# A change to a kernel

A Trainium2 kernel in Tile for eight cores. Each change is traced through the code before it is run; then its result is given, and at the end why.

## The inputs

From the reference program:

~~~python
kernel_name = 'mk_audio_tower_d1_tok_audfeat2048_r4_64c16b'
~~~

The reference program's inputs, by name, type and shape, before any split over the cores:

~~~text
x: bfloat16 [64, 96, 512]
L0_attn_Wq: bfloat16 [2048, 512]
L0_attn_Wk: bfloat16 [512, 512]
L0_attn_Wv: bfloat16 [512, 512]
L0_attn_Wo: bfloat16 [512, 2048]
L0_attn_qn_w: bfloat16 [128]
L0_attn_kn_w: bfloat16 [128]
L0_ffn_w1: bfloat16 [1408, 512]
L0_ffn_w2: bfloat16 [1408, 512]
L0_ffn_w3: bfloat16 [512, 1408]
~~~

## The kernel

This version passes the check below.

~~~python
import numpy as np
import concourse.tile as tile
from concourse import mybir
F32 = mybir.dt.float32
BF = mybir.dt.bfloat16
F16 = mybir.dt.float16
I32 = mybir.dt.int32
AF = mybir.ActivationFunctionType
OP = mybir.AluOpType
AX = mybir.AxisListType
GRP = [list(range(8))]
R8 = ("core_a", "core_b", "hbm")
def input_shard_spec():
    return {
        "x": (R8, None, None),
        "L0_attn_Wq": (R8, None),
        "L0_attn_Wk": (("core_a", "core_b"), "hbm"),
        "L0_attn_Wv": (R8, None),
        "L0_attn_Wo": (None, R8),
        "L0_ffn_w1": ("hbm", ("core_a", "core_b")),
        "L0_ffn_w2": ("hbm", ("core_a", "core_b")),
        "L0_ffn_w3": (R8, None),
    }
def _rope_tab():
    inv = 1.0 / 10000.0 ** (np.arange(0, 128, 2, dtype=np.float32) / 128)
    f = (np.arange(32, dtype=np.float32)[None, :] * inv[:, None]).astype(np.float32)
    c, s = np.cos(f), np.sin(f)
    m = np.zeros((128, 32, 2), np.float32)
    m[0:64, :, 0], m[0:64, :, 1] = c, s
    m[64:128, :, 0], m[64:128, :, 1] = -s, c
    return m
FL = {
    "ab1": "D", "ab2": "A", "cx00": "D", "cx01": "A", "cx02": "A", "cx03": "A", "cx10": "A", "cx11": "A", "cx12": "D",
    "cx13": "A", "dk0": "P", "dk1": "D", "kr0": "D", "kr1": "D", "mf0": "A", "mf1": "A", "mf2": "D", "my00": "A",
    "my01": "A", "my10": "A", "my11": "A", "pb0": "D", "pb1": "D", "prk0": "A", "prk1": "A", "pt0": "D", "pt1": "A",
    "qa0": "D", "qa1": "D", "qa2": "D", "qb0": "P", "qb1": "P", "qb2": "D", "qc0": "D", "qc1": "P", "qc2": "D",
    "qr00": "D", "qr01": "D", "qr02": "A", "qr03": "A", "qr04": "A", "qr05": "D", "qr10": "A", "qr11": "A", "qr12": "A",
    "qr13": "A", "qr14": "A", "qr15": "A", "sc0": "P", "sc1": "D", "u00": "A", "u01": "A", "u02": "A", "u03": "A",
    "u04": "A", "u10": "A", "u11": "D", "u12": "A", "u13": "A", "u14": "A", "vv0": "D", "vv1": "A",
}
def kernel(tc, ins, outs):
    import ml_dtypes
    nc = tc.nc
    bf = ml_dtypes.bfloat16
    rope_d = nc.inline_tensor(_rope_tab().reshape(128, 64).astype(np.float16), name="ropec")
    ident_np = np.zeros((128, 256), np.float32)
    ident_np[:, 0:128] = np.eye(128)
    ident_np[:, 128:256] = 2 * np.eye(128)
    ident_d = nc.inline_tensor(ident_np.astype(bf), name="identc")
    mk = np.zeros((32, 640), np.float32)
    for t in range(32):
        mk[t, t:128:32] = 1.0
        for r in range(16):
            mk[t, 128 + 32 * r + t + 1 : 128 + 32 * r + 32] = -3.0e38
    mask_d = nc.inline_tensor(mk.astype(bf), name="maskc")
    bo = np.zeros((128, 4), np.float32)
    for b in range(4):
        bo[32 * b : 32 * b + 32, b] = 1.0
    bo_d = nc.inline_tensor(bo.astype(bf), name="blkones")
    x = ins["x"]
    out = outs[0]
    from contextlib import ExitStack
    with ExitStack() as es:
        cp = es.enter_context(tc.sbuf_pool(name="cp", bufs=1))
        wk = es.enter_context(tc.sbuf_pool(name="wk", bufs=2))
        psS = es.enter_context(tc.psum_pool(name="psS", bufs=2))
        psG = es.enter_context(tc.psum_pool(name="psG", bufs=2))
        def bigps(name, dt=F32, n=512):
            return psS.tile([128, 2, n], dt, name=name, tag="S")
        def psA(shape, name, dt=F32):
            return psG.tile(shape, dt, name=name, tag="GA")
        def psB(shape, name, dt=F32):
            return psG.tile(shape, dt, name=name, tag="GB")
        PS = (psA, psB)
        wu = cp.tile([128, 1], F32, name="wu")
        nc.vector.memset(wu[:], 0.0)
        wu2 = cp.tile([128, 1], F32, name="wu2")
        nc.scalar.activation(wu2[:], wu[:], AF.Exp)
        ident = cp.tile([128, 2, 128], BF, name="ident")
        mask = cp.tile([32, 640], BF, name="mask")
        bones = cp.tile([128, 4], BF, name="bones")
        rtab = cp.tile([128, 32, 2], F16, name="rtab")
        rdiag = cp.tile([128, 64], F16, name="rdiag")
        rope = cp.tile([128, 32, 2, 64], F16, name="rope")
        ropev = rope[:].rearrange("p t a f -> p t (a f)")
        ones = cp.tile([128, 128], BF, name="ones")
        nc.vector.memset(ones[:], 1.0)
        onesf = cp.tile([128, 128], F32, name="onesf")
        nc.vector.memset(onesf[:], 1.0)
        om = cp.tile([128, 128], BF, name="om")
        nc.vector.memset(om[:], 1.0 / 512)
        nhalf = cp.tile([128, 16], F32, name="nhalf")
        nc.vector.memset(nhalf[:], -0.5)
        vT = cp.tile([128, 4, 8, 33], BF, name="vT")
        nc.vector.memset(vT[:, :, :, 32:33], 1.0)
        pg = cp.tile([128, 4], F32, name="pg")
        nc.vector.memset(pg[:], 0.0)
        xt = cp.tile([128, 2, 3, 512], BF, name="xt")
        xq, xk, xv = xt[:, :, 0, :], xt[:, :, 1, :], xt[:, :, 2, :]
        wqn = cp.tile([128, 2, 512], BF, name="wqn", tag="wq")
        wkn = cp.tile([128, 256], BF, name="wkn")
        wvn = cp.tile([64, 512], BF, name="wvn")
        w12n = cp.tile([88, 2, 8, 128], BF, name="w12n")
        won = cp.tile([128, 4, 256], BF, name="won", tag="wo")
        nw = cp.tile([128, 2], BF, name="nw")
        def ldx(b, eng):
            g, i = divmod(b, 4)
            eng.dma_start(out=xt[32 * i : 32 * i + 32, g], in_=x[b].rearrange("(w c) t -> c w t", w=3))
        ldx(0, nc.sync)
        ldx(1, nc.scalar)
        for b in range(2, 8):
            ldx(b, nc.sync)
        nc.scalar.dma_start(out=wqn[:], in_=ins["L0_attn_Wq"].rearrange("(a p) f -> p a f", p=128))
        nc.scalar.dma_start(out=ident[:], in_=ident_d[:, :].rearrange("p (a f) -> p a f", a=2))
        nc.scalar.dma_start(out=wkn[:], in_=ins["L0_attn_Wk"][:, :])
        nc.scalar.dma_start(out=wvn[:], in_=ins["L0_attn_Wv"][:, :])
        nc.sync.dma_start(out=bones[:], in_=bo_d[:, :])
        nc.sync.dma_start(out=won[:], in_=ins["L0_attn_Wo"].rearrange("(a p) f -> p a f", p=128))
        nc.sync.dma_start(out=rtab[:], in_=rope_d[:, :].rearrange("p (t a) -> p t a", a=2))
        nc.sync.dma_start(out=nw[:, 0:1], in_=ins["L0_attn_qn_w"].rearrange("(p o) -> p o", o=1))
        nc.sync.dma_start(out=nw[:, 1:2], in_=ins["L0_attn_kn_w"].rearrange("(p o) -> p o", o=1))
        nc.sync.dma_start(out=mask[:], in_=mask_d[:, :])
        I = ident[:, 0, :]
        I2 = ident[:, 1, :]
        Ih = cp.tile([128, 128], F16, name="Ih")
        nw1 = cp.tile([128, 2], F32, name="nw1")
        mA = cp.tile([128, 1536], BF, name="mA", tag="mA")
        eA = cp.tile([128, 8, 1536], BF, name="eA")
        mG = cp.tile([128, 4], F32, name="mG")
        eG = cp.tile([128, 8, 4], F32, name="eG")
        mO = cp.tile([128, 2, 512], BF, name="mO")
        eO = cp.tile([128, 8, 2, 512], BF, name="eO")
        mF1 = cp.tile([128, 704], BF, name="mF1")
        eF = [cp.tile([128, 8, 704], BF, name=f"eF{w}") for w in range(2)]
        e3 = cp.tile([128, 8, 11, 64], BF, name="e3")
        my = [[cp.tile([128, 256], BF, name=f"my{g}{h}") for h in range(2)] for g in range(2)]
        ey = [[cp.tile([128, 8, 256], BF, name=f"ey{g}{h}") for h in range(2)] for g in range(2)]
        gam = cp.tile([128, 4], F32, name="gam")
        thr = cp.tile([128, 2, 4], F32, name="thr")
        cc = es.enter_context(
            tc.collective(
                replica_groups=GRP,
                shared_outs=[eA[:], eG[:], eO[:], eF[0][:], eF[1][:], e3[:], *[t[:] for r in ey for t in r]],
                sems=13,
            )
        )
        S = cc.sems
        def bcast(e, m, sem, pat):
            inc = cc.remote_dma_broadcast_einops(e[:], m[:], remote_sem=sem, repeat=pat)
            cc.wait_inc(sem, inc, acquire=[e[:]])
        SC = float(1.0 / np.sqrt(32.0))
        hT = [cp.tile([128, 4, 128], BF, name=f"hT{g}") for g in range(2)]
        y1 = [cp.tile([128, 4, 128], F16, name=f"y1{g}") for g in range(2)]
        vv = [cp.tile([128, 4, 128], F16, name=f"v{g}") for g in range(2)]
        uq = [cp.tile([128, 80, 32], BF, name="uqA"), None]
        sq = [cp.tile([128, 80, 32], BF, name="sqA"), None]
        h2 = [cp.tile([128, 4, 128], BF, name=f"h2{g}") for g in range(2)]
        y2 = [cp.tile([128, 4, 128], F16, name=f"y2{g}") for g in range(2)]
        def warm(n, ps=psA):
            pw = ps([128, 512], "pw") if ps is not None else bigps("pw")[:, 0, :]
            for _ in range(4 * n):
                nc.tensor.matmul(pw[:, 0:128], ones[:], ones[:, 0:128], start=True, stop=True)
        def q_prep():
            pt = psB([128, 4, 256], "ptq", BF)
            for d in range(4):
                for a in range(2):
                    nc.tensor.transpose(pt[:, d, a * 128 : (a + 1) * 128], wqn[:, a, d * 128 : (d + 1) * 128], I)
            nc.vector.tensor_copy(mA[:, 0:1024], pt[:].rearrange("p d f -> p (d f)"))
        def kv_prep():
            pt = psB([128, 512], "ptk", BF)
            for d in range(2):
                nc.tensor.transpose(pt[:, d * 128 : (d + 1) * 128], wkn[:, d * 128 : (d + 1) * 128], I)
            for d in range(4):
                nc.tensor.transpose(pt[:, 256 + d * 64 : 256 + (d + 1) * 64], wvn[:, d * 128 : (d + 1) * 128], I[0:64, 0:64])
            nc.vector.tensor_copy(mA[:, 1024:1536], pt[:])
            bcast(eA, mA, S[0], "R p f -> S p R f")
            w3n = cp.tile([64, 1408], BF, name="w3n", tag="wq")
            nc.vector.memset(w12n[0:1, 0, 0, 0:1], 0.0)
            nc.vector.memset(w12n[0:1, 1, 0, 0:1], 0.0)
            nc.vector.memset(w3n[0:1, 0:1], 0.0)
            nc.sync.dma_start(out=w12n[:, 0], in_=ins["L0_ffn_w1"].rearrange("(a p) f -> p a f", p=88))
            nc.sync.dma_start(out=w12n[:, 1], in_=ins["L0_ffn_w2"].rearrange("(a p) f -> p a f", p=88))
            nc.sync.dma_start(out=w3n[:], in_=ins["L0_ffn_w3"][:, :])
            return w3n
        def rope_build():
            nc.vector.tensor_tensor(rdiag[:], ident[:, 0, 0:64], ident[:, 0, 64:128], OP.add)
            for c in range(4):
                sl = slice(8 * c, 8 * c + 8)
                nc.gpsimd.tensor_tensor(
                    rope[:, sl],
                    rdiag[:].unsqueeze(1).unsqueeze(1).to_broadcast([128, 8, 2, 64]),
                    rtab[:, sl].unsqueeze(3).to_broadcast([128, 8, 2, 64]),
                    OP.mult,
                )
        def wo_prep():
            pt = psB([128, 2, 512], "pto", BF)
            for i in range(2):
                for a in range(4):
                    nc.tensor.transpose(pt[:, i, a * 128 : (a + 1) * 128], won[:, a, i * 128 : (i + 1) * 128], I)
            nc.vector.tensor_copy(mO[:], pt[:])
            bcast(eO, mO, S[2], "R p d f -> S p R d f")
        def vtrans(g):
            pt = psB([128, 4, 128], f"ptv{g}", BF)
            for sb in range(4):
                nc.tensor.transpose(pt[:, sb, :], xv[:, g, sb * 128 : (sb + 1) * 128], I)
            nc.vector.tensor_copy(vT[:, :, 4 * g : 4 * g + 4, 0:32], pt[:].rearrange("p s (b c) -> p s b c", b=4))
        mb = cp.tile([128, 2], BF, name="mb")
        fl = cp.tile([1, 1], I32, name="fl")
        def bound():
            sx = []
            for g in range(2):
                sx.append(wk.tile([128, 2, 512], BF, name="sx", tag="qt", bufs=2))
                nc.vector.tensor_tensor(sx[g][:], xt[:, g, 0:2, :], xt[:, g, 0:2, :], OP.mult)
                yield
            pn = psA([128, 2, 2, 16], "pn")
            for g in range(2):
                for w in range(2):
                    for tb in range(4):
                        nc.tensor.matmul(pn[:, w, g, 4 * tb : 4 * tb + 4], sx[g][:, w, tb * 128 : (tb + 1) * 128], bones[:], start=True, stop=True)
            nc.vector.tensor_reduce(mb[:], pn[:].rearrange("p w g f -> p w (g f)"), AX.X, OP.max)
            yield
            pm = psA([1, 2, 128], "pmb")
            for w in range(2):
                nc.tensor.matmul(pm[:, w, :], mb[:, w : w + 1], I, start=True, stop=True)
            m2 = cp.tile([1, 2], F32, name="m2")
            nc.vector.tensor_reduce(m2[:], pm[:], AX.X, OP.max)
            m3_ = cp.tile([1, 1], F32, name="m3_")
            nc.vector.tensor_tensor(m3_[:], m2[:, 0:1], m2[:, 1:2], OP.mult)
            nc.vector.tensor_scalar(fl[:], m3_[:], 50000.0, None, OP.is_le)
            yield
        pTs, pos = {}, {}
        def s_tile(n):
            pr, sb = divmod(n, 4)
            g, i0 = divmod(2 * pr, 4)
            if sb == 0:
                pTs[pr] = wk.tile([128, 4, 2, 512], BF, name="pT")
            p = bigps("s2")
            for j in range(2):
                sl = slice(32 * (i0 + j), 32 * (i0 + j) + 32)
                nc.tensor.matmul(p[:, j, :], xk[sl, g, sb * 128 : (sb + 1) * 128], xq[sl, g, :], start=True, stop=True)
            nc.scalar.activation(pTs[pr][:, sb], p[:], AF.Exp, scale=SC)
        def pv(n):
            pr, sb = divmod(n, 4)
            g, i0 = divmod(2 * pr, 4)
            if sb == 0:
                pos[pr] = psB([128, 2, 4, 33], "po")
            po, pT = pos[pr], pTs[pr]
            for j in range(2):
                for tb in range(4):
                    first = sb == 0 and j == 0 and tb == 0
                    nc.tensor.matmul(po[:, j, tb, :], pT[:, sb, j, tb * 128 : (tb + 1) * 128], vT[:, sb, 2 * pr + j, :], start=first, stop=(sb == 3), skip_group_check=True)
            if sb == 3:
                rc = wk.tile([128, 2, 4, 1], F32, name="rc")
                nc.vector.reciprocal(rc[:], po[:, :, :, 32:33])
                for j in range(2):
                    i = i0 + j
                    nc.vector.tensor_tensor(hT[g][:, :, 32 * i : 32 * i + 32], po[:, j, :, 0:32], rc[:, j].to_broadcast([128, 4, 32]), OP.mult)
        def tok_slow(b, big=False):
            g, i = divmod(b, 4)
            qs, ks = xq[32 * i : 32 * i + 32, g, :], xk[32 * i : 32 * i + 32, g, :]
            mx = wk.tile([128, 4], F32, name="mx", bufs=1)
            for tb in range(4):
                p = bigps("s1")[:, 0, :] if big else psA([128, 512], "s1")[:]
                nc.tensor.matmul(p, qs[:, tb * 128 : (tb + 1) * 128], ks, start=True, stop=True)
                nc.vector.tensor_reduce(mx[:, tb : tb + 1], p, AX.X, OP.max, negate=True)
            dg = wk.tile([128, 4, 128], BF, name="dg", bufs=1)
            for tb in range(4):
                nc.vector.tensor_scalar(dg[:, tb, :], I, mx[:, tb : tb + 1], None, OP.mult)
            pT = wk.tile([128, 4, 512], BF, name="pTs", tag="ctx", bufs=1)
            for sb in range(4):
                p = bigps("s3")[:, 0, :] if big else psA([128, 512], "s3")[:]
                nc.tensor.matmul(p, ks[:, sb * 128 : (sb + 1) * 128], qs, start=True, stop=False)
                nc.tensor.matmul(p, ones[:], dg[:].rearrange("p a f -> p (a f)"), start=False, stop=True)
                nc.scalar.activation(pT[:, sb, :], p, AF.Exp, scale=SC)
            po = bigps("pos")[:, 0, 0:132].rearrange("p (a f) -> p a f", a=4) if big else psB([128, 4, 33], "pos")[:]
            for tb in range(4):
                for sb in range(4):
                    nc.tensor.matmul(po[:, tb, :], pT[:, sb, tb * 128 : (tb + 1) * 128], vT[:, sb, b, :], start=(sb == 0), stop=(sb == 3))
            rc = wk.tile([128, 4, 1], F32, name="rcs", bufs=1)
            nc.vector.reciprocal(rc[:], po[:, :, 32:33])
            nc.vector.tensor_tensor(hT[g][:, :, 32 * i : 32 * i + 32], po[:, :, 0:32], rc[:].to_broadcast([128, 4, 32]), OP.mult)
        def ev(key, o, i, scale=None):
            if FL[key] == "A":
                if scale is None:
                    nc.scalar.copy(o, i)
                else:
                    nc.scalar.activation(o, i, AF.Copy, scale=scale)
            elif scale is None:
                nc.vector.tensor_copy(o, i)
            else:
                nc.vector.tensor_scalar(o, i, scale, None, OP.mult)
        def el(key):
            return nc.gpsimd if FL[key] == "P" else nc.vector
        def layernorm(g, src, y):
            ps = PS[g]
            pm = ps([128, 128], "pm")
            for d in range(4):
                nc.tensor.matmul(pm[:], om[:], src[:, d, :], start=(d == 0), stop=(d == 3))
            yield
            xc = wk.tile([128, 4, 128], BF, name="xc")
            nc.vector.tensor_tensor(xc[:], src[:], pm[:].unsqueeze(1).to_broadcast([128, 4, 128]), OP.subtract)
            yield
            s2 = wk.tile([128, 4, 128], BF, name="s2q")
            nc.vector.tensor_tensor(s2[:], xc[:], xc[:], OP.mult)
            yield
            pv_ = ps([128, 1], "pv")
            for d in range(4):
                nc.tensor.matmul(pv_[:], s2[:, d, :], om[:, 0:1], start=(d == 0), stop=(d == 3))
            yield
            va = wk.tile([128, 1], F32, name="va")
            nc.vector.tensor_scalar(va[:], pv_[:], 1e-5, None, OP.add)
            rs = wk.tile([128, 1], F32, name="rs")
            nc.gpsimd.tensor_tensor(rs[:], va[:], nhalf[:, 0:1], OP.pow)
            yield
            dg = wk.tile([128, 128], BF, name="dgl")
            nc.vector.tensor_scalar(dg[:], I, rs[:], None, OP.mult)
            yield
            pb = ps([128, 128], "pbl")
            nc.tensor.matmul(pb[:], ones[:], dg[:], start=True, stop=True)
            yield
            nc.vector.tensor_tensor(y[:], xc[:], pb[:].unsqueeze(1).to_broadcast([128, 4, 128]), OP.mult)
            yield
        krs, rqs = {}, {}
        def qkv(g):
            ps = PS[g]
            y = y1[g]
            if g == 1:
                uq[1] = wk.tile([128, 80, 32], BF, name="uqB", tag="pT")
                sq[1] = wk.tile([128, 80, 32], BF, name="sqB", tag="pT")
            u, s2 = uq[g], sq[g]
            st = {}
            def kchain(n):
                if n == 0:
                    pss = bigps("pssk")
                    for kg in range(4):
                        nc.tensor.matmul(pss[:, 0, kg : kg + 1], s2[:, 64 + 4 * kg : 68 + 4 * kg, :], ones[:, 0:1], start=True, stop=True)
                    yield
                    ss = wk.tile([128, 4], F32, name="ssk")
                    nc.vector.tensor_scalar(ss[:], pss[:, 0, 0:4], 1.0 / 128, 1e-6, OP.mult, OP.add)
                    rk = wk.tile([128, 4], F32, name="rk")
                    nc.gpsimd.tensor_tensor(rk[:], ss[:], nhalf[:, 0:4], OP.pow)
                    st["rk"] = rk
                    yield
                elif n == 1:
                    dk = wk.tile([128, 4, 128], F16, name="dk", bufs=1)
                    el(f"dk{g}").tensor_tensor(dk[:], I.unsqueeze(1).to_broadcast([128, 4, 128]), st["rk"][:].unsqueeze(2).to_broadcast([128, 4, 128]), OP.mult)
                    st["dk"] = dk
                    yield
                else:
                    prk = bigps("prk")
                    nc.tensor.matmul(prk[:, 0, :], ones[:], st["dk"][:].rearrange("p a f -> p (a f)"), start=True, stop=True)
                    yield
                    kr = wk.tile([128, 16, 32], F16, name="kr")
                    ev(f"prk{g}", kr[:].rearrange("p h t -> p (h t)"), prk[:, 0, :])
                    krs[g] = kr
                    yield
            for n, hb in enumerate([4, 0, 1, 2, 3]):
                p = ps([128, 4, 128], "pq")
                for j in range(4):
                    for d in range(4):
                        if hb < 4:
                            hd = 4 * hb + j
                            w = eA[:, hd // 2, d * 256 + (hd % 2) * 128 : d * 256 + (hd % 2) * 128 + 128]
                        else:
                            w = eA[:, 2 * j + d // 2, 1024 + (d % 2) * 128 : 1152 + (d % 2) * 128]
                        nc.tensor.matmul(p[:, j, :], w, y[:, d, :], start=(d == 0), stop=(d == 3))
                    if j == 1:
                        yield
                yield
                c = 0 if hb < 4 else 1
                src = p[:].rearrange("p h (b t) -> p h b t", b=4)
                pat = "p (b h) t -> p h b t" if hb < 4 else "p (h b) t -> p h b t"
                sl = slice(16 * hb, 16 * hb + 16)
                ev(f"u{g}{n}", u[:, sl, :].rearrange(pat, b=4), src, nw1[:, c : c + 1])
                yield
                nc.scalar.activation(s2[:, sl, :].rearrange(pat, b=4), src, AF.Square)
                yield
                if 1 <= n <= 3:
                    yield from kchain(n - 1)
            pvv = ps([128, 512], "pvv")
            for d in range(4):
                nc.tensor.matmul(pvv[:], y[:, d, :], eA[:, :, 1280 + d * 64 : 1344 + d * 64], start=(d == 0), stop=(d == 3))
            yield
            ev(f"vv{g}", vv[g][:].rearrange("p g d -> p (g d)"), pvv[:])
            yield
        def attn(g):
            ps = PS[g]
            u, s2, v = uq[g], sq[g], vv[g]
            pss = ps([128, 16], "pss")
            for k in range(16):
                nc.tensor.matmul(pss[:, k : k + 1], s2[:, 4 * k : 4 * k + 4, :], ones[:, 0:1], start=True, stop=True)
            yield
            ss = wk.tile([128, 16], F32, name="ss")
            nc.vector.tensor_scalar(ss[:], pss[:], 128e-6, None, OP.add)
            rq = wk.tile([128, 16, 1], F32, name="rq")
            nc.gpsimd.tensor_tensor(rq[:].rearrange("p a o -> p (a o)"), ss[:], nhalf[:], OP.pow)
            yield
            qr = wk.tile([128, 80, 32], F16, name="qr")
            t0 = 0
            for n, w in enumerate([6, 6, 5, 5, 5, 5]):
                p = ps([128, 6, 80], "pqr")
                for t in range(w):
                    nc.tensor.matmul(p[:, t, :], ropev[:, t0 + t, :], u[:, :, t0 + t], start=True, stop=True)
                yield
                ev(f"qr{g}{n}", qr[:, :, t0 : t0 + w], p[:, 0:w, :].rearrange("p t h -> p h t"))
                t0 += w
                yield
            kr = krs[g]
            el(f"kr{g}").tensor_tensor(kr[:], kr[:], qr[:, 64:80, :], OP.mult)
            yield
            psc = ps([128, 16, 32], "psc")
            nc.tensor.matmul(psc[:].rearrange("p a s -> p (a s)"), mask[:, 0:128], mask[:, 128:640], start=True, stop=False)
            for k in range(16):
                nc.tensor.matmul(psc[:, k, :], qr[:, 4 * k : 4 * k + 4, :], kr[:, k, :], start=False, stop=(k == 15))
            yield
            mx = wk.tile([128, 16, 1], F32, name="mxa")
            nc.vector.tensor_reduce(mx[:].rearrange("p a o -> p (a o)"), psc[:], AX.X, OP.max)
            yield
            sc = wk.tile([128, 16, 32], F32, name="sc", bufs=1)
            nc.vector.tensor_tensor(sc[:], psc[:], mx[:].to_broadcast([128, 16, 32]), OP.subtract)
            yield
            el(f"sc{g}").tensor_tensor(sc[:], sc[:], rq[:].to_broadcast([128, 16, 32]), OP.mult)
            yield
            ex = wk.tile([128, 16, 32], F16, name="ex")
            nc.scalar.activation(ex[:], sc[:], AF.Exp)
            yield
            sm = wk.tile([128, 16, 1], F32, name="sm")
            nc.vector.tensor_reduce(sm[:].rearrange("p a o -> p (a o)"), ex[:], AX.X, OP.add)
            yield
            rc = wk.tile([128, 16, 1], F32, name="rca")
            nc.vector.reciprocal(rc[:], sm[:])
            yield
            pb = wk.tile([128, 16, 32], F16, name="pb")
            el(f"pb{g}").tensor_tensor(pb[:], ex[:], rc[:].to_broadcast([128, 16, 32]), OP.mult)
            yield
            ppt = ps([128, 4, 128], "ppt", F16)
            pbv = pb[:].rearrange("p (g b) s -> p g (b s)", g=4)
            for gg in range(4):
                nc.tensor.transpose(ppt[:, gg, :], pbv[:, gg, :], Ih[:])
            yield
            pTa = wk.tile([128, 4, 128], F16, name="pTa")
            ev(f"pt{g}", pTa[:], ppt[:])
            yield
            if g == 0:
                ctx = wk.tile([128, 16, 4, 32], F16, name="ctx", bufs=1)
            else:
                ctx = wk.tile([128, 16, 4, 32], F16, name="ctx1", tag="pT")
            for b in range(4):
                pc = ps([128, 16, 32], "pc")
                sl = slice(32 * b, 32 * b + 32)
                for gg in range(4):
                    nc.tensor.matmul(pc[:, 4 * gg : 4 * gg + 4, :], v[sl, gg, :], pTa[sl, gg, :], start=True, stop=True)
                yield
                ev(f"cx{g}{b}", ctx[:, :, b, :], pc[:])
                yield
            po = ps([128, 4, 128], "pwo")
            cv = ctx[:].rearrange("p h b t -> p h (b t)")
            for D in range(4):
                for hd in range(16):
                    nc.tensor.matmul(po[:, D, :], eO[:, hd // 2, hd % 2, D * 128 : (D + 1) * 128], cv[:, hd, :], start=(hd == 0), stop=(hd == 15))
                yield
            nc.vector.tensor_tensor(h2[g][:], po[:], hT[g][:], OP.add)
            yield
        def ffn(g):
            hid = wk.tile([128, 12, 128], F16, name="hid")
            for ab in range(3):
                na = min(4, 11 - 4 * ab)
                p = bigps("pf")
                for w in range(2):
                    wv = eF[w][:].rearrange("p (d h) f -> p d (h f)", d=4)
                    for j in range(na):
                        a = 4 * ab + j
                        for d in range(4):
                            nc.tensor.matmul(p[:, w, j * 128 : (j + 1) * 128], wv[:, d, 128 * a : 128 * a + 128], y2[g][:, d, :], start=(d == 0), stop=(d == 3))
                    yield
                th = wk.tile([128, 512], F16, name="th", bufs=1)
                nc.scalar.activation(th[:, 0 : na * 128], p[:, 0, 0 : na * 128], AF.Tanh, scale=-0.5)
                yield
                nc.vector.scalar_tensor_tensor(hid[:, 4 * ab : 4 * ab + na].rearrange("p a f -> p (a f)"), th[:, 0 : na * 128], 1.0, p[:, 1, 0 : na * 128], OP.add, OP.mult)
                yield
            for h in range(2):
                p = PS[g]([128, 256], "py")
                for d in range(2):
                    nc.tensor.matmul(p[:, d * 128 : (d + 1) * 128], h2[g][:, 2 * h + d, :], I2, start=(d == 0), stop=False, skip_group_check=True)
                for a in range(11):
                    nc.tensor.matmul(p[:], hid[:, a, :], e3[:, 4 * h : 4 * h + 4, a, :], start=False, stop=(a == 10), skip_group_check=True)
                yield
                ev(f"my{g}{h}", my[g][h][:], p[:], 0.5)
                yield
                w = 32 if g == 1 and h == 1 else 128
                parts = [slice(k, k + w) for k in range(0, 128, w)]
                for k, p_ in enumerate(parts):
                    sem = S[6 + 2 * g + h + k]
                    inc = cc.remote_dma_broadcast_einops(ey[g][h][p_], my[g][h][p_], remote_sem=sem, repeat="R p f -> S p R f")
                    cc.wait_inc(sem, inc, acquire=[ey[g][h][p_]])
                yield
                ov = out.rearrange("(r g b) t (h d) -> g h (b t) r d", r=8, g=2, h=2)[g, h]
                for p_ in parts:
                    nc.sync.dma_start(out=ov[p_], in_=ey[g][h][p_])
                yield
        def gather_ffn():
            ab = wk.tile([88, 1024], BF, name="ab", tag="qt", bufs=2)
            nc.scalar.activation(ab[:], w12n[:, 0].rearrange("p a f -> p (a f)"), AF.Abs, accum_out=pg[0:88, 0:1])
            yield
            for w, src in ((1, w12n[:, 1].rearrange("p a f -> p (a f)")), (2, w3n[:])):
                n = src.shape[0]
                if FL[f"ab{w}"] == "A":
                    ab = wk.tile([n, src.shape[1]], BF, name="ab", tag="qt", bufs=2)
                    nc.scalar.activation(ab[:], src, AF.Abs, accum_out=pg[0:n, w : w + 1])
                else:
                    nc.vector.tensor_reduce(pg[0:n, w : w + 1], src, AX.X, OP.add, apply_absolute_value=True)
                yield
            pgt = bigps("pgt")
            nc.tensor.matmul(pgt[:, 0, 0:4], onesf[:], pg[:], start=True, stop=True)
            yield
            nc.vector.tensor_copy(mG[:], pgt[:, 0, 0:4])
            yield
            bcast(eG, mG, S[1], "R p f -> S p R f")
            yield
            nc.vector.tensor_reduce(gam[:], eG[:].rearrange("p r f -> p f r"), AX.X, OP.add)
            n = 1.0 / (1408 * 512)
            nc.vector.tensor_scalar(thr[:, 0, :], gam[:], 0.5 * n, 0.5e-8, OP.mult, OP.add)
            nc.vector.tensor_scalar(thr[:, 1, :], gam[:], -0.5 * n, -0.5e-8, OP.mult, OP.add)
            yield
            for w in range(2):
                t = wk.tile([88, 8, 128], BF, name="qt", tag="qt", bufs=2)
                el(f"qa{w}").tensor_scalar(t[:], w12n[:, w], thr[0:88, 0, w : w + 1], None, OP.is_gt)
                yield
                el(f"qc{w}").tensor_scalar(w12n[:, w], w12n[:, w], thr[0:88, 1, w : w + 1], None, OP.is_lt)
                yield
                el(f"qb{w}").tensor_tensor(t[:], w12n[:, w], t[:], OP.subtract)
                yield
                pt = bigps(f"ptw{w}", BF, 352)
                ptv = pt[:].rearrange("p a f -> p (a f)")
                for a in range(8):
                    nc.tensor.transpose(ptv[:, a * 88 : (a + 1) * 88], t[:, a, :], I[0:88, 0:88])
                yield
                mF = mF1 if w else cp.tile([128, 704], BF, name="mF0", tag="mA")
                ev(f"mf{w}", mF[:], ptv)
                yield
                bcast(eF[w], mF, S[3 + w], "R p f -> S p R f")
                yield
            q3 = wk.tile([64, 1408], BF, name="q3", tag="qt", bufs=2)
            el("qa2").tensor_scalar(q3[:], w3n[:], thr[0:64, 0, 2:3], None, OP.is_gt)
            yield
            el("qc2").tensor_scalar(w3n[:], w3n[:], thr[0:64, 1, 2:3], None, OP.is_lt)
            yield
            el("qb2").tensor_tensor(q3[:], w3n[:], q3[:], OP.subtract)
            yield
            pt = bigps("ptw3", BF, 352)
            ptv = pt[:].rearrange("p a f -> p (a f)").rearrange("p (a f) -> p a f", f=64)
            for a in range(11):
                nc.tensor.transpose(ptv[:, a, :], q3[:, a * 128 : (a + 1) * 128], I[0:64, 0:64])
            yield
            m3 = cp.tile([128, 11, 64], BF, name="m3", tag="wo")
            ev("mf2", m3[:], ptv)
            yield
            bcast(e3, m3, S[5], "R p a f -> S p R a f")
            yield
        E = mybir.EngineType
        ms = ExitStack()
        ms.enter_context(tc.manual_schedule(engines={E.PE, E.Activation, E.DVE, E.Pool, E.SP}))
        B0 = bound()
        LN = [layernorm(g, hT[g], y1[g]) for g in range(2)]
        LM = [layernorm(g, h2[g], y2[g]) for g in range(2)]
        Q = [qkv(g) for g in range(2)]
        G = gather_ffn()
        st = {"b": B0, "l": LN[0], "L": LN[1], "m": LM[0], "M": LM[1], "q": Q[0], "Q": Q[1], "g": G}
        st["a"], st["A"], st["f"], st["F"] = attn(0), attn(1), ffn(0), ffn(1)
        def tok_s():
            for n in range(4, 16):
                s_tile(n)
                yield
        def tok_p():
            for n in range(1, 16):
                pv(n)
                yield
        safe = []
        def tok_j():
            safe.append(nc.values_load(fl[0:1, 0:1], min_val=0, max_val=1))
            with tc.If(safe[0] == 0):
                for b in range(4):
                    tok_slow(b)
            yield
        def tok_i():
            with tc.If(safe[0] == 0):
                for b in range(4, 8):
                    tok_slow(b, True)
            yield
        def filler(ps):
            while True:
                warm(1, ps)
                yield
        def once(f, *args):
            f(*args)
            yield
        st["s"], st["p"], st["i"], st["w"] = tok_s(), tok_p(), tok_i(), filler(None)
        st["x"], st["j"], st["o"], st["v"] = filler(psA), tok_j(), once(wo_prep), once(vtrans, 1)
        def go(order):
            for c in order:
                if c != " ":
                    next(st[c], None)
        warm(6)
        s_tile(0)
        s_tile(1)
        warm(1)
        q_prep()
        s_tile(2)
        vtrans(0)
        s_tile(3)
        w3n = kv_prep()
        pv(0)
        go("b b")
        nc.vector.tensor_copy(Ih[:], I)
        nc.vector.tensor_scalar(nw1[:], nw[:], 1.0, None, OP.add)
        rope_build()
        go(
            "sppspxsbvsbpspppsjsosllpsppslllplspxllsppqqqpqqqiqqqLqgLLqqqqqqLqqqqLqqLLqLqQQqggaaQQaQaaQ"
            "agggaaaQaQQQQaaaaQQaQQQgQQQaQQQQaQaQqggqAagaAAAAAaaaAAAAAaAAgAgggaaAaaAAaaaaAQaaagQagAAAAA"
            "AAaAAAgAggggggaAgAAmAmAmmAAmmmAmAfMMMfffgfMMffMffMfMFFffFfFffFFFFFFFfFfFfFfFFFFFfF"
        )
        del st["w"], st["x"]
        for c in st:
            for _ in st[c]:
                print("left", c)
        ms.close()
~~~

## The check

Each version is built for the chip and then run in the instruction-level simulator with its race detector on. The run must end, and the outputs must be finite and agree with the reference within bounds. A version can fail by a data race, a semaphore race, a deadlock, NaN or inf, wrong values, a read of memory that it has not written, or a refusal by the build. The simulator fills memory that was never written with NaN and refuses most reads of bytes that still belong to an earlier tile. Tile gives a tile its slot at its first write; tiles of one tag take their slots in the order in which the code first writes them, while other ready work may be reordered; a deadlock over slots is found when the kernel is built.

## Change 1, to the kernel above

~~~diff
--- before.py
+++ after.py
@@ -1,6 +1,7 @@
 import numpy as np
 import concourse.tile as tile
 from concourse import mybir
+from concourse.replica_groups import get_cc_xor_peer_info
 F32 = mybir.dt.float32
 BF = mybir.dt.bfloat16
 F16 = mybir.dt.float16
@@ -141,7 +142,7 @@
             tc.collective(
                 replica_groups=GRP,
                 shared_outs=[eA[:], eG[:], eO[:], eF[0][:], eF[1][:], e3[:], *[t[:] for r in ey for t in r]],
-                sems=13,
+                sems=10,
             )
         )
         S = cc.sems
@@ -487,17 +488,6 @@
                 yield
                 ev(f"my{g}{h}", my[g][h][:], p[:], 0.5)
                 yield
-                w = 32 if g == 1 and h == 1 else 128
-                parts = [slice(k, k + w) for k in range(0, 128, w)]
-                for k, p_ in enumerate(parts):
-                    sem = S[6 + 2 * g + h + k]
-                    inc = cc.remote_dma_broadcast_einops(ey[g][h][p_], my[g][h][p_], remote_sem=sem, repeat="R p f -> S p R f")
-                    cc.wait_inc(sem, inc, acquire=[ey[g][h][p_]])
-                yield
-                ov = out.rearrange("(r g b) t (h d) -> g h (b t) r d", r=8, g=2, h=2)[g, h]
-                for p_ in parts:
-                    nc.sync.dma_start(out=ov[p_], in_=ey[g][h][p_])
-                yield
         def gather_ffn():
             ab = wk.tile([88, 1024], BF, name="ab", tag="qt", bufs=2)
             nc.scalar.activation(ab[:], w12n[:, 0].rearrange("p a f -> p (a f)"), AF.Abs, accum_out=pg[0:88, 0:1])
@@ -623,4 +613,19 @@
         for c in st:
             for _ in st[c]:
                 print("left", c)
+        pieces = [(0, 0), (0, 1), (1, 0), (1, 1)]
+        for arm in tc.SwitchCoreId([E.Pool], n=128):
+            me = arm.logical % 8
+            if me:
+                to = get_cc_xor_peer_info(int(arm.logical), me)
+                for g, h in pieces:
+                    cc.remote_dma(ey[g][h][:, me, :], my[g][h][:], remote_sem=S[6 + 2 * g + h], pid=to.peer_pid, routing_id=to.peer_routing_id, dma_engine_mask=to.peer_dma_mask)
+            else:
+                inc = sum(bin(get_cc_xor_peer_info(int(arm.logical) ^ r, r).peer_dma_mask).count("1") for r in range(1, 8))
+                for g, h in pieces:
+                    cc.wait_inc(S[6 + 2 * g + h], inc, acquire=[ey[g][h][:]])
+        for g, h in pieces:
+            ov = out.rearrange("(r g b) t (h d) -> g h (b t) r d", r=8, g=2, h=2)[g, h]
+            nc.sync.dma_start(out=ov[:, 0], in_=my[g][h][:])
+            nc.sync.dma_start(out=ov[:, 1:8], in_=ey[g][h][:, 1:8])
         ms.close()
~~~

### Trace

1. The diff, hunk by hunk.
- The import adds `get_cc_xor_peer_info`.
- `sems=13` becomes `sems=10`, so `S` is indexed 0 to 9.
- In `ffn`, the block after `ev(f"my{g}{h}", ...)` goes: the broadcast of `my[g][h]` into `ey[g][h]`, its `wait_inc` on `S[6]` to `S[12]`, the output DMA, and two yields.
- After the drain loop, a `SwitchCoreId` on Pool sends `my` to a peer's `ey[:, me, :]` on the arms with `me` nonzero, and waits on `S[6]` to `S[9]` on the arms with `me` zero. Eight `nc.sync` DMAs into `out` follow, outside the switch.

2. Semaphore indices. The remaining uses are `S[0]` (eA), `S[1]` (eG), `S[2]` (eO), `S[3 + w]` for w = 0, 1, `S[5]` (e3), and `S[6 + 2 * g + h]`, which gives 6, 7, 8, 9 for the four pieces. The old maximum was 6+2+1+3 = 12, from the four parts of the last piece. With that split gone, ten semaphores cover every index. This closes.

3. The generators. Does the loss of yields break the order string? `go` calls `next(st[c], None)`, so an exhausted generator does nothing. Each `ffn` half now yields after its matmuls and after `ev`. Surplus `f` and `F` letters are harmless, and the loop `for c in st: for _ in st[c]` drains what is left. The matmul for `py` and the `ev` into `my` keep their relative order. All four `my` tiles are written before the switch is traced.

4. Peers. For logical core 5, `me` = 5 and the XOR peer is 5 ^ 5 = 0. For core 1 it is 1 ^ 1 = 0, and for core 7 it is 7 ^ 7 = 0. For a logical id such as 13, `me` = 5 and the peer is 8, the zero member of that aligned group. All seven nonzero members therefore target the member whose `me` is 0, and no member targets any other.

5. Semaphore counts. Does the wait on core 0 get exactly its increments? For each piece, core r sends one `remote_dma` with its own `peer_dma_mask`. Core 0 sums `bin(mask).count("1")` over r = 1 to 7, with the arguments `(arm.logical ^ r, r)`; at logical 0 these are `(r, r)`, the same pair the sender passes. If a DMA adds one per engine in its mask, the sum equals the total. The Trainium skill says that the engines a DMA uses finish independently and that only the full count means all data landed. Waiting for the total over seven senders therefore does not pass early, and each piece has its own semaphore, so pieces cannot fill one another's count. The per-mask increment itself is not printed. No hang and no ambiguous wait is visible.

6. Shapes. `ey[g][h]` is `[128, 8, 256]`, so `ey[:, me, :]` is `[128, 256]`, the shape of `my[g][h]`. Indexing `ov` by `[g, h]` leaves `(b t) r d`, which is `[128, 8, 256]`. `ov[:, 0]` is `[128, 256]` and `ov[:, 1:8]` is `[128, 7, 256]`, so both DMAs match their sources. The two destinations are disjoint in r. Every operand lies in SBUF or DRAM, and `nc.sync` issues plain copies without a cast.

7. Writes into core 0's `ey`. Senders 1 to 7 write slots 1 to 7, which are disjoint. The `ey` tiles have `bufs=1`, a name each, and no earlier reader or writer in this kernel, so an early arrival overwrites nothing in use. On core 0 the read of `ey[:, 1:8]` follows `wait_inc(..., acquire=[ey[g][h][:]])`, which names that tile. Core 0 takes its own part from `my`, so the unfilled slot 0 of `ey` is never read. On core 0 the output is complete: r = 0 from its own `my`, r = 1 to 7 from the peers.

8. The other seven cores. Which line writes `ey` on core 3? The removed broadcast with `repeat="R p f -> S p R f"` delivered every core's `my` to all members, and its `wait_inc` ran on every core. That pair was the only writer of local `ey` on cores 1 to 7. In the new code core 3 takes the arm `if me:`, whose destination resolves to `to.peer_pid`, that is core 0. No core sends to core 3. The listing has no memset of `ey`; the vector memsets reach `wu`, `ones`, `onesf`, `om`, `nhalf`, `vT`, `pg`, and single elements of `w12n` and `w3n`.

9. The reads on those cores. The last loop stands outside `for arm in ...`, so it runs on all eight cores. On core 3, `nc.sync.dma_start(out=ov[:, 1:8], in_=ey[g][h][:, 1:8])` copies 128 × 7 × 256 elements per piece out of bytes that nothing wrote. The simulator fills such bytes with NaN. These bytes belonged to no earlier tile, since `ey` comes from a one-slot pool under its own name. The DMA therefore moves NaN into `out` for r = 1 to 7 in all four pieces.

10. Could the values on cores 1 to 7 be irrelevant? The passing version filled `out` completely on each core, and the check wants the outputs finite. No printed line restricts the check to core 0. If it does look only there, step 7 says the result is right. The selection of compared cores is not printed, so some doubt stays.

11. A second consequence on those cores: `ov[:, 0]` receives `my[g][h][:]` of the local core. On core 3 that is rank 3's rows in rank 0's place, which is finite but wrong. The NaN in the other seven eighths is present on every schedule as well.

12. Neighbours. The Pool queue has no later work behind the switch. The senders' source reads of `my` follow the writes from `ev`, which are traced earlier on the same tiles, and nothing rewrites `my` afterwards. The sync queue holds only output DMAs at the end.

13. Weighing. Semaphore counts, shapes, slots and the gather on core 0 close. What remains is certain on every schedule: seven of eight cores copy never-written `ey` into `out`, so NaN is expected in their outputs, ahead of the misplaced finite part. A checker that names the unwritten read directly is the nearest alternative, and a check of core 0 alone is the path to a pass.

Verdict before the run: it produces NaN or inf (chance of passing: 23 in 100).

### Result

The version read memory that it had not written, or went out of bounds.

~~~text
concourse.bass_interp.WorkerFailure: Worker process crashed during simulation: 2 (exit code 1), 3 (exit code 1), 4 (exit code 1), 5 (exit code 1), 6 (exit code 1), 7 (exit code 1), 8 (exit code 1)
Worker 2 raised RuntimeError: Attempt to read data for sbuf tensor ey00_169 (id: 43) accessed memory that's uninitialized
(The other workers' errors are in this exception's `raised`, and on stderr.)
~~~

## Why change 1 failed

Another version passed the same check. Against the failing version:

~~~diff
--- before.py
+++ after.py
@@ -614,7 +614,7 @@
             for _ in st[c]:
                 print("left", c)
         pieces = [(0, 0), (0, 1), (1, 0), (1, 1)]
-        for arm in tc.SwitchCoreId([E.Pool], n=128):
+        for arm in tc.SwitchCoreId([E.Pool, E.SP], n=128):
             me = arm.logical % 8
             if me:
                 to = get_cc_xor_peer_info(int(arm.logical), me)
@@ -624,8 +624,7 @@
                 inc = sum(bin(get_cc_xor_peer_info(int(arm.logical) ^ r, r).peer_dma_mask).count("1") for r in range(1, 8))
                 for g, h in pieces:
                     cc.wait_inc(S[6 + 2 * g + h], inc, acquire=[ey[g][h][:]])
-        for g, h in pieces:
-            ov = out.rearrange("(r g b) t (h d) -> g h (b t) r d", r=8, g=2, h=2)[g, h]
-            nc.sync.dma_start(out=ov[:, 0], in_=my[g][h][:])
-            nc.sync.dma_start(out=ov[:, 1:8], in_=ey[g][h][:, 1:8])
+                    ov = out.rearrange("(r g b) t (h d) -> g h (b t) r d", r=8, g=2, h=2)[g, h]
+                    nc.sync.dma_start(out=ov[:, 0], in_=my[g][h][:])
+                    nc.sync.dma_start(out=ov[:, 1:8], in_=ey[g][h][:, 1:8])
         ms.close()
~~~

On the arms where `me` is nonzero, the only transfer is `cc.remote_dma(ey[g][h][:, me, :], ...)`, whose XOR peer is the member with `me` equal to 0. The removed broadcast was the only line that filled the local `ey` on the other seven cores. The final loop stands outside the switch, so those seven also issue `nc.sync.dma_start(out=ov[:, 1:8], in_=ey[g][h][:, 1:8])`. The first piece reads `ey00`, which nothing wrote there. Worker 2 reports exactly that tensor; workers 2 to 8 crashed and worker 1 is not listed, likely the core with `me` 0. The rule is the message's: a `dma_start` that reads uninitialized SBUF, as here, stops the run.

`wait_inc` only declares a count, and the join pads the other arms, so waiting supplies no data to those cores.

The repair adds `E.SP` to the switch and moves both output DMAs into the `me == 0` arm. That removes the bad reads, a cure rather than a silencing. A chip would likely copy leftover bytes into `out` on seven cores (not run), but the passing version leaves `out` unwritten there, so the check evidently needs core 0's result only.

The trace in hindsight. The cause was found, but the forecast named the wrong first failure. Steps 8 and 9 decided it: seven cores read `ey` that nothing wrote. Step 9 is false in "The DMA therefore moves NaN into `out`": the simulator raised an error at the read, so no NaN reached an output. Step 11's "NaN in the other seven eighths is present" and step 13's "NaN is expected in their outputs" repeat it.

Step 10's doubt is settled: the passing version writes `out` on core 0 only, so the other cores' outputs are not needed. Step 13 is still false in "a check of core 0 alone is the path to a pass": the unwritten read on the other seven stops the run, whichever outputs are compared. Step 11's misplaced rank 0 rows are absent from the passing version. Step 5 rested on the unprinted increment per mask; the pass agrees with it.

To carry over. When a broadcast to all cores becomes a gather to one, check that every read of the gathered buffer also sits in that core's arm, because code after the switch runs on cores whose copy nobody wrote.
